# A change to a kernel

A Trainium2 kernel in Tile for eight cores. Each change is traced through the code before it is run; then its result is given, and at the end why.

## The inputs

From the reference program:

~~~python
kernel_name = 'mk_hybrid_d1_jaxref_r8_9d45ff'
~~~

The reference program's inputs, by name, type and shape, before any split over the cores:

~~~text
L0_attn_a_x: bfloat16 [8, 256, 128]
L0_attn_a_norm_scale: bfloat16 [128]
L0_attn_a_in_w: bfloat16 [128, 512]
L0_attn_a_in_b: bfloat16 [512]
L0_attn_a_conv_w: bfloat16 [4, 256]
L0_attn_a_conv_b: bfloat16 [256]
L0_attn_a_xproj_w: bfloat16 [256, 96]
L0_attn_a_dt_w: bfloat16 [64, 256]
L0_attn_a_dt_b: bfloat16 [256]
L0_attn_a_A_log: bfloat16 [256, 16]
L0_attn_a_D: bfloat16 [256]
L0_attn_a_out_w: bfloat16 [256, 128]
L0_attn_a_out_b: bfloat16 [128]
L0_attn_b_W_uv: bfloat16 [128, 640]
L0_attn_b_b_uv: bfloat16 [640]
L0_attn_b_gamma: bfloat16 [2, 128]
L0_attn_b_beta: bfloat16 [2, 128]
L0_attn_b_W_out: bfloat16 [256, 128]
L0_attn_b_b_out: bfloat16 [128]
L0_ffn_router_w: bfloat16 [128, 8]
L0_ffn_w_gate: bfloat16 [8, 128, 352]
L0_ffn_w_up: bfloat16 [8, 128, 352]
L0_ffn_w_down: bfloat16 [8, 352, 128]
~~~

## The kernel

This version passes the check below.

~~~python
import concourse.bass as bass
import concourse.tile as tile
from concourse import mybir
F32 = mybir.dt.float32
BF = mybir.dt.bfloat16
ACT = mybir.ActivationFunctionType
ALU = mybir.AluOpType
P = 128
T = 256
H = 128
I = 256
N = 16
R = 64
K = 4
E = 8
INTER = 352
NT = E * INTER // P
SILU_SET = "silu_and_others"
EXP_SET = "natural_log_exp_and_others"
def input_shard_spec():
    return {"L0_attn_a_x": (("core_a", "core_b", "hbm"), None, None)}
def mixed_tiles():
    res = []
    for e in range(1, E):
        if (e * INTER) % P:
            res.append(((e * INTER) // P, e, (e * INTER) % P))
    return res
class Moe:
    def __init__(self, net, tag, src, dtype):
        self.net, self.tag, self.src = net, tag, src
        self.res = net.t([P, H], dtype, "res_" + tag)
        self.dW = net.t([P, E, P], BF, "dW_" + tag)
        self.xs = net.t([P, E, P], BF, "xs_" + tag)
        self.hd = net.t([P, NT, P], BF, "hid_" + tag)
        self.sg = net.t([P, NT, P], BF, "sg_" + tag)
        self.po, self.pu = None, {}
    def norm(self):
        net, nc, tag = self.net, self.net.nc, self.tag
        self.mv, self.rs = net.stats(self.src[:], tag)
        self.xc = net.t([P, H], F32, "xc_" + tag)
        nc.vector.tensor_scalar(out=self.xc[:], in0=self.src[:], scalar1=self.mv[:, 0:1], scalar2=None, op0=ALU.subtract)
    def evac(self, eng, out, in_):
        if eng is self.net.nc.scalar:
            self.net.act(out, in_, ACT.Copy)
        else:
            eng.tensor_copy(out=out, in_=in_)
    def route(self, eng):
        net = self.net
        xcT = net.t([P, P], F32, "xcT_" + self.tag)
        pt = net.bank("T")
        net.mm(pt[:, :P], self.xc[:], net.identf[:], True, True)
        self.evac(eng, xcT[:], pt[:, :P])
        self.pr = net.bank("ACC")
        net.mm(self.pr[:, :E], xcT[:], net.routerf[:], True, True)
    def scale(self):
        net = self.net
        self.xn = net.t([P, H], BF, "xn_" + self.tag)
        net.nc.vector.tensor_scalar(out=self.xn[:], in0=self.xc[:], scalar1=self.rs[:], scalar2=None, op0=ALU.mult)
    def transpose(self, eng):
        net = self.net
        self.xT = net.t([P, P], BF, "xT_" + self.tag)
        pt = net.bank("T")
        net.mm(pt[:, :P], self.xn[:], net.ident[:], True, True)
        self.evac(eng, self.xT[:], pt[:, :P])
    def top2(self):
        net, nc, tag, pr = self.net, self.net.nc, self.tag, self.pr
        top = net.t([P, 8], F32, "top" + tag)
        nmid = net.t([P, 1], F32, "nmid" + tag)
        self.d = net.t([P, E], F32, "d" + tag)
        self.sel = net.t([P, E], F32, "sel" + tag)
        nc.vector.max(out=top[:], in_=pr[:, :E])
        nc.vector.tensor_scalar(out=nmid[:], in0=top[:, 0:1], scalar1=top[:, 1:2], scalar2=0.5, op0=ALU.add, op1=ALU.mult)
        nc.vector.tensor_scalar(out=self.d[:], in0=pr[:, :E], scalar1=nmid[:], scalar2=None, op0=ALU.subtract)
        nc.vector.tensor_scalar(out=self.sel[:], in0=pr[:, :E], scalar1=top[:, 1:2], scalar2=0.5, op0=ALU.is_ge, op1=ALU.mult)
        net.act(self.d[:], self.d[:], ACT.Tanh, scale=self.rs[:])
    def weights(self):
        net = self.net
        self.we = net.t([P, E], F32, "we" + self.tag)
        net.nc.vector.scalar_tensor_tensor(out=self.we[:], in0=self.d[:], scalar=1.0, in1=self.sel[:], op0=ALU.add, op1=ALU.mult)
    def spread(self):
        for e in range(0, E, 4):
            self.net.diag(self.dW[:, e : e + 4], self.we[:, e : e + 4], 4)
    def experts(self, k):
        net, es = self.net, slice(4 * k, 4 * k + 4)
        pxs = net.bank("T")
        net.mm(pxs[:], self.xn[:], self.dW[:, es].rearrange("p e t -> p (e t)"), True, True)
        net.act(self.xs[:, es].rearrange("p e t -> p (e t)"), pxs[:], ACT.Copy)
    def gate(self, k):
        net, w = self.net, min(4, NT - 4 * k)
        wgf = net.wg[:].rearrange("p e i -> p (e i)")
        pg = net.bank("A")
        for q in range(w):
            net.mm(pg[:, q * P : (q + 1) * P], wgf[:, (4 * k + q) * P : (4 * k + q + 1) * P], self.xT[:], True, True)
        net.act(self.sg[:, 4 * k : 4 * k + w].rearrange("p g t -> p (g t)"), pg[:, : w * P], ACT.Silu)
    def up(self, k):
        net, w = self.net, min(4, NT - 4 * k)
        wuf = net.wu[:].rearrange("p e i -> p (e i)")
        pu = self.pu[k] = net.bank("B")
        for q in range(w):
            gg = 4 * k + q
            o = pu[:, q * P : (q + 1) * P]
            if gg in net.mixed:
                e, _, z = net.mixed[gg]
                net.mm(o, net.wuz[:, z, 0], self.xs[:, e - 1], True, False)
                net.mm(o, net.wuz[:, z, 1], self.xs[:, e], False, True)
            else:
                net.mm(o, wuf[:, gg * P : (gg + 1) * P], self.xs[:, gg * P // INTER], True, True)
    def hid(self, k):
        w = min(4, NT - 4 * k)
        gs = slice(4 * k, 4 * k + w)
        self.net.nc.vector.tensor_tensor(out=self.hd[:, gs].rearrange("p g t -> p (g t)"), in0=self.pu.pop(k)[:, : w * P],
                                         in1=self.sg[:, gs].rearrange("p g t -> p (g t)"), op=ALU.mult)
    def down(self, k):
        net = self.net
        if k == 0:
            self.po = net.bank("ACC")
        for g in range(4 * k, min(4 * k + 4, NT)):
            net.mm(self.po[:, :H], self.hd[:, g], net.wd[:, g], g == 0, g == NT - 1)
    def finish(self):
        self.net.nc.vector.tensor_tensor(out=self.res[:], in0=self.po[:, :H], in1=self.src[:], op=ALU.add)
class Gau:
    def __init__(self, net, s, src):
        self.net, self.s, self.src = net, s, src
        self.tag, self.ts = f"g{s}", slice(s * P, (s + 1) * P)
    def norm(self):
        self.mv, self.rs = self.net.stats(self.src[:], self.tag)
    def scale(self):
        net = self.net
        self.xn = net.t([P, H], BF, "xn_" + self.tag)
        net.nc.vector.tensor_scalar(out=self.xn[:], in0=self.src[:], scalar1=self.mv[:, 0:1], scalar2=self.rs[:],
                                    op0=ALU.subtract, op1=ALU.mult)
    transpose, evac = Moe.transpose, Moe.evac
    def qk(self):
        net, nc, g = self.net, self.net.nc, self.net.gbf
        base = net.t([P, P], BF, "base" + self.tag)
        pb = net.bank("T")
        net.mm(pb[:, :P], net.buv[:, 512:640], net.ones[:, :P], True, False)
        net.mm(pb[:, :P], net.wuv[:, 512:640], self.xT[:], False, True)
        net.act(base[:], pb[:, :P], ACT.Silu)
        nc.vector.tensor_scalar(out=net.kT[:, self.ts], in0=base[:], scalar1=g[:, 1:2], scalar2=g[:, 3:4], op0=ALU.mult, op1=ALU.add)
        nc.vector.tensor_scalar(out=net.qT[:, self.ts], in0=base[:], scalar1=g[:, 0:1], scalar2=g[:, 2:3], op0=ALU.mult, op1=ALU.add)
    def vu(self):
        net = self.net
        pv = net.bank("T")
        net.mm(pv[:, :256], net.ones[:, :P], net.buv[:, 256:512], True, False)
        net.mm(pv[:, :256], self.xT[:], net.wuv[:, 256:512], False, True)
        net.act(net.v[:, self.s], pv[:, :256], ACT.Silu)
        pu = net.bank("T")
        for c in range(2):
            cs = slice(c * P, (c + 1) * P)
            net.mm(pu[:, cs], net.buv[:, cs], net.ones[:, :P], True, False)
            net.mm(pu[:, cs], net.wuv[:, cs], self.xT[:], False, True)
        net.act(net.u[:, :, self.ts], pu[:, :T].rearrange("p (c t) -> p c t", c=2), ACT.Silu)
class Attn:
    def __init__(self, net, s, g):
        self.net, self.s, self.src, self.ts = net, s, g.src, g.ts
        self.res = net.t([P, H], F32, f"x3_{s}")
    def scores(self):
        net, nc = self.net, self.net.nc
        psc = net.bank("B")
        for j in range(2):
            net.mm(psc[:, j * P : (j + 1) * P], net.kT[:, j * P : (j + 1) * P], net.qT[:, self.ts], True, True)
        rl = net.t([P, 2 * P], BF, f"rl{self.s}")
        self.sq = net.t([P, 2, P], BF, f"sq{self.s}")
        if self.s == 0:
            nc.vector.tensor_scalar(out=rl[:], in0=psc[:, :T], scalar1=0.0, scalar2=None, op0=ALU.max)
        else:
            net.act(rl[:], psc[:, :T], ACT.Relu)
        nc.vector.tensor_tensor(out=self.sq[:].rearrange("p j n -> p (j n)"), in0=rl[:], in1=rl[:], op=ALU.mult)
    def apply(self):
        net = self.net
        pa = net.bank("A")
        for c in range(2):
            for j in range(2):
                net.mm(pa[:, c * P : (c + 1) * P], net.v[:, j, c * P : (c + 1) * P], self.sq[:, j], j == 0, j == 1)
        self.ua = net.t([P, 2, P], BF, f"ua{self.s}")
        net.nc.vector.tensor_tensor(out=self.ua[:], in0=pa[:, :T].rearrange("p (c t) -> p c t", c=2),
                                    in1=net.u[:, :, self.ts], op=ALU.mult)
    def out(self):
        net = self.net
        po = net.bank("ACC")
        net.mm(po[:, :H], net.ones[:, :P], net.b_out[:], True, False)
        for c in range(2):
            net.mm(po[:, :H], self.ua[:, c], net.w_out[:, c], False, c == 1)
        net.nc.vector.tensor_tensor(out=self.res[:], in0=po[:, :H], in1=self.src[:], op=ALU.add)
class Net:
    def __init__(self, tc, ins, out, sb, pools):
        self.tc, self.nc, self.ins, self.out = tc, tc.nc, ins, out
        self.sb, self.pools = sb, pools
    def t(self, shape, dtype, name, **kw):
        return self.sb.tile(shape, dtype, name=name, **kw)
    def bank(self, tag):
        return self.pools[tag].tile([P, 512], F32, name="ps_" + tag)
    def mm(self, out, lhsT, rhs, start, stop):
        return self.nc.tensor.matmul(out, lhsT=lhsT, rhs=rhs, start=start, stop=stop)
    def act(self, out, in_, func, **kw):
        return self.nc.scalar.activation(out=out, in_=in_, func=func, **kw)
    def diag(self, out, col, n):
        self.nc.gpsimd.affine_select(out=out, in_=col.unsqueeze(2).broadcast_to([P, n, P]), pattern=[[0, n], [-1, P]],
                                     base=0, channel_multiplier=1, compare_op=ALU.is_equal, fill=0.0)
    def consts(self):
        nc = self.nc
        warm = self.t([P, 512], BF, "warm")
        nc.vector.memset(warm[:], 1.0)
        self.mhalf = self.t([P, 1], F32, "mhalf")
        nc.vector.memset(self.mhalf[:], -0.5)
        self.ones = self.t([1, T], BF, "ones")
        nc.vector.memset(self.ones[:], 1.0)
        self.xT = self.t([P, K - 1 + T], BF, "xT")
        nc.vector.memset(self.xT[:, : K - 1], 0.0)
        self.b5 = self.t([K + 1, I], BF, "b5")
        nc.vector.memset(self.b5[:], 1.0)
        self.aall = self.t([P, 4, 4, 4, P], F32, "aall")
        nc.vector.memset(self.aall[:].rearrange("p a b c t -> p (a b c) t")[:, :, 0:1], 0.0)
        self.ident = self.t([P, P], BF, "ident")
        nc.gpsimd.memset(self.ident[:], 1.0)
        nc.gpsimd.affine_select(out=self.ident[:], in_=self.ident[:], pattern=[[-1, P]], base=0,
                                channel_multiplier=1, compare_op=ALU.is_equal, fill=0.0)
        self.identf = self.t([P, P], F32, "identf")
        nc.gpsimd.tensor_copy(out=self.identf[:], in_=self.ident[:])
        self.mask = self.t([K + 1, T], BF, "mask")
        nc.gpsimd.memset(self.mask[:], 1.0)
        nc.gpsimd.affine_select(out=self.mask[:], in_=self.mask[:], pattern=[[1, T]], base=1 - K,
                                channel_multiplier=1, compare_op=ALU.is_ge, fill=0.0)
        wb = self.bank("B")
        for _ in range(10):
            self.mm(wb[:], warm[:, :P], warm[:], True, True)
    def loads(self):
        nc, i, t = self.nc, self.ins, self.t
        sp, aq, pq = nc.sync, nc.scalar, nc.gpsimd
        row = lambda ap: ap.rearrange("(o i) -> o i", o=1)
        self.x = [t([P, H], BF, f"x{s}") for s in range(2)]
        self.in_w = t([P, 2 * I], BF, "in_w")
        self.convw_bc = t([P, K, I], BF, "convw_bc")
        self.alog = t([P, 2, N], BF, "alog")
        self.xproj = t([P, 2, R + 2 * N], BF, "xproj")
        self.dt_w = t([R, I], BF, "dt_w")
        self.nscale = t([P, 1], BF, "nscale")
        self.c5 = t([K + 1, I], BF, "c5")
        self.dt_b = t([1, I], BF, "dt_b")
        self.dcol = t([P, 2], BF, "dcol")
        self.in_bg = t([1, I], BF, "in_bg")
        sp.dma_start(out=self.x[0][:], in_=i["L0_attn_a_x"][0, 0:P, :])
        aq.dma_start(out=self.in_w[:, :I], in_=i["L0_attn_a_in_w"][:, :I])
        sp.dma_start(out=self.x[1][:], in_=i["L0_attn_a_x"][0, P:T, :])
        aq.dma_start(out=self.convw_bc[:], in_=i["L0_attn_a_conv_w"][:, :].partition_broadcast(P))
        sp.dma_start(out=self.alog[:], in_=i["L0_attn_a_A_log"][:, :].rearrange("(c p) n -> p c n", p=P))
        pq.dma_start(out=self.nscale[:], in_=i["L0_attn_a_norm_scale"][:].rearrange("(p o) -> p o", o=1))
        sp.dma_start(out=self.xproj[:], in_=i["L0_attn_a_xproj_w"][:, :].rearrange("(c p) r -> p c r", p=P))
        sp.dma_start(out=self.dt_w[:], in_=i["L0_attn_a_dt_w"][:, :])
        sp.dma_start(out=self.c5[:K], in_=i["L0_attn_a_conv_w"][:, :])
        sp.dma_start(out=self.b5[:K], in_=i["L0_attn_a_in_b"][:I].partition_broadcast(K))
        sp.dma_start(out=self.c5[K:], in_=row(i["L0_attn_a_conv_b"][:]))
        sp.dma_start(out=self.dt_b[:], in_=row(i["L0_attn_a_dt_b"][:]))
        sp.dma_start(out=self.in_w[:, I:], in_=i["L0_attn_a_in_w"][:, I:])
        sp.dma_start(out=self.in_bg[:], in_=row(i["L0_attn_a_in_b"][I:]))
        sp.dma_start(out=self.dcol[:], in_=i["L0_attn_a_D"][:].rearrange("(c p) -> p c", p=P))
    def late_loads(self):
        nc, i, t = self.nc, self.ins, self.t
        sp = nc.sync
        row = lambda ap: ap.rearrange("(o i) -> o i", o=1)
        self.out_w = t([P, 2, H], BF, "out_w")
        sp.dma_start(out=self.out_w[:], in_=i["L0_attn_a_out_w"][:, :].rearrange("(c p) h -> p c h", p=P))
        self.out_b = t([1, H], BF, "out_b")
        sp.dma_start(out=self.out_b[:], in_=row(i["L0_attn_a_out_b"][:]))
        self.router = t([P, E], BF, "router")
        sp.dma_start(out=self.router[:], in_=i["L0_ffn_router_w"][:, :])
        self.wg = t([P, E, INTER], BF, "wg")
        self.wu = t([P, E, INTER], BF, "wu")
        self.wd = t([P, NT, H], BF, "wd")
        h2 = E // 2
        for a in range(2):
            es = slice(a * h2, (a + 1) * h2)
            sp.dma_start(out=self.wg[:, es], in_=i["L0_ffn_w_gate"][es].rearrange("e h i -> h e i"))
            sp.dma_start(out=self.wu[:, es], in_=i["L0_ffn_w_up"][es].rearrange("e h i -> h e i"))
        sp.dma_start(out=self.wd[:], in_=i["L0_ffn_w_down"][:, :, :].flatten().rearrange("(n p h) -> p n h", p=P, h=H))
        self.wuv = t([P, 640], BF, "wuv")
        sp.dma_start(out=self.wuv[:], in_=i["L0_attn_b_W_uv"][:, :])
        self.buv = t([1, 640], BF, "buv")
        sp.dma_start(out=self.buv[:], in_=row(i["L0_attn_b_b_uv"][:]))
        self.gb = t([P, 4], BF, "gb")
        sp.dma_start(out=self.gb[:, 0:2], in_=i["L0_attn_b_gamma"][:, :].rearrange("g p -> p g"), allow_slow_non_contiguous=True)
        sp.dma_start(out=self.gb[:, 2:4], in_=i["L0_attn_b_beta"][:, :].rearrange("g p -> p g"), allow_slow_non_contiguous=True)
        self.w_out = t([P, 2, H], BF, "w_out")
        sp.dma_start(out=self.w_out[:], in_=i["L0_attn_b_W_out"][:, :].rearrange("(c p) h -> p c h", p=P))
        self.b_out = t([1, H], BF, "b_out")
        sp.dma_start(out=self.b_out[:], in_=row(i["L0_attn_b_b_out"][:]))
    def stats(self, src, tag, rms=False):
        nc = self.nc
        st = self.t([P, 6], F32, "st_" + tag)
        mv = self.t([P, 2], F32, "mv_" + tag)
        ve = self.t([P, 1], F32, "ve_" + tag)
        rs = self.t([P, 1], F32, "rs_" + tag)
        nc.vector.bn_stats(out=st[:], in_=src)
        nc.vector.bn_aggr(out=mv[:], in_=st[:])
        if rms:
            nc.vector.tensor_scalar(out=ve[:], in0=mv[:, 1:2], scalar1=1.0 + 1e-6, scalar2=1e-11, op0=ALU.mult, op1=ALU.add)
        else:
            nc.vector.tensor_scalar(out=ve[:], in0=mv[:, 1:2], scalar1=1e-5, scalar2=None, op0=ALU.add)
        nc.gpsimd.tensor_tensor(out=rs[:], in0=ve[:], in1=self.mhalf[:], op=ALU.pow)
        return mv, rs
    def mamba_pre(self):
        nc, t, tc = self.nc, self.t, self.tc
        ident, T3 = self.ident, (lambda ap: ap.rearrange("p (c t) -> p c t", c=2))
        nc.scalar.preload_act_table_set(EXP_SET)
        self.a_neg = t([P, 2, N], F32, "a_neg")
        self.act(self.a_neg[:], self.alog[:], ACT.Exp)
        nc.scalar.preload_act_table_set(SILU_SET)
        nsc = t([P, 1], F32, "nsc")
        wk = t([P, K, I], BF, "wk")
        xn = [t([P, H], BF, f"xn_m{s}") for s in range(2)]
        mv, rs = [None] * 2, [None] * 2
        for s in range(2):
            mv[s], rs[s] = self.stats(self.x[s][:], f"m{s}", rms=True)
        nc.vector.tensor_copy(out=nsc[:], in_=self.nscale[:])
        pt = [None] * 2
        for s in range(2):
            nc.vector.tensor_scalar(out=xn[s][:], in0=self.x[s][:], scalar1=mv[s][:, 0:1], scalar2=rs[s][:],
                                    op0=ALU.subtract, op1=ALU.mult)
            pt[s] = self.bank("T")
            self.mm(pt[s][:, :P], xn[s][:], ident[:], True, True)
        def make_wk(c):
            cs = slice(c * P, (c + 1) * P)
            nc.vector.tensor_tensor(out=wk[:, :, cs], in0=self.in_w[:, cs].unsqueeze(1).broadcast_to([P, K, P]),
                                    in1=self.convw_bc[:, :, cs], op=ALU.mult)
        def make_xT(s):
            nc.vector.tensor_scalar(out=self.xT[:, K - 1 + s * P : K - 1 + (s + 1) * P], in0=pt[s][:, :P], scalar1=nsc[:],
                                    scalar2=None, op0=ALU.mult)
        make_wk(0)
        make_xT(0)
        make_wk(1)
        make_xT(1)
        nc.vector.tensor_tensor(out=self.c5[:], in0=self.c5[:], in1=self.b5[:], op=ALU.mult)
        nc.vector.tensor_scalar(out=self.a_neg[:], in0=self.a_neg[:], scalar1=-1.0, scalar2=None, op0=ALU.mult)
        xpT = t([R, 2, P], BF, "xpT")
        px = self.bank("B")
        for c in range(2):
            self.mm(px[:R, c * P : (c + 1) * P], self.xproj[:, c, :R], ident[:], True, True)
        self.act(xpT[:].rearrange("p c i -> p (c i)"), px[:R, :T], ACT.Copy)
        wz = t([P, 2, I], BF, "wz")
        self.conv = conv = t([P, 2, T], BF, "conv")
        self.dA = t([P, 2, N, P], BF, "dA")
        self.dB = t([P, 2, N, P], BF, "dB")
        self.dC = t([P, 2, N, P], BF, "dC")
        for q in range(4):
            self.diag(self.dA[:, 0, 4 * q : 4 * q + 4], self.a_neg[:, 0, 4 * q : 4 * q + 4], 4)
        pc = [None] * 2
        for s in range(2):
            ts = slice(s * P, (s + 1) * P)
            pc[s] = self.bank("A")
            for c in range(2):
                cs = slice(c * P, (c + 1) * P)
                for k in range(K):
                    self.mm(pc[s][:, cs], wk[:, k, cs], self.xT[:, s * P + k : s * P + k + P], k == 0, False)
                self.mm(pc[s][:, cs], self.c5[:, cs], self.mask[:, ts], False, True)
            if s == 0:
                pw = self.bank("B")
                for c in range(2):
                    self.mm(pw[:, c * I : (c + 1) * I], xpT[:, c], self.dt_w[:], True, True)
                self.act(wz[:].rearrange("p c i -> p (c i)"), pw[:], ACT.Copy)
            self.act(conv[:, :, ts], T3(pc[s][:, :T]), ACT.Silu)
        nc.scalar.preload_act_table_set(EXP_SET)
        self.bc = t([P, 2, 2 * N], F32, "bc")
        self.delta = t([P, 2, T], BF, "delta")
        self.dxT = t([P, 2, 2, P], BF, "dxT")
        zm = t([P, 2, T], F32, "zm")
        dx = t([P, 2, T], BF, "dx")
        pz, pb = [None] * 2, [None] * 2
        def z_mm(s):
            ts = slice(s * P, (s + 1) * P)
            pz[s] = self.bank("ACC")
            for c in range(2):
                cs = slice(c * P, (c + 1) * P)
                self.mm(pz[s][:, cs], self.dt_b[:, cs], self.ones[:, :P], True, False)
                for k in range(2):
                    self.mm(pz[s][:, cs], wz[:, k, cs], conv[:, k, ts], False, k == 1)
        def bc_mm(s):
            pb[s] = self.bank("T")
            for c in range(2):
                self.mm(pb[s][:, : 2 * N], conv[:, c, s * P : (s + 1) * P], self.xproj[:, c, R:], c == 0, c == 1)
        def z_min(s, cr):
            ts = slice(s * P, (s + 1) * P)
            nc.vector.tensor_scalar(out=zm[:, cr, ts], in0=T3(pz[s][:, :T])[:, cr], scalar1=30.0, scalar2=None, op0=ALU.min)
        def bc_evac(s):
            nc.vector.tensor_copy(out=self.bc[:, s], in_=pb[s][:, : 2 * N])
        def z_exp(s, cr):
            ts = slice(s * P, (s + 1) * P)
            self.act(zm[:, cr, ts], zm[:, cr, ts], ACT.Exp)
        def z_ln(s, cr):
            ts = slice(s * P, (s + 1) * P)
            self.act(zm[:, cr, ts], zm[:, cr, ts], ACT.Ln, bias=1.0)
        def z_delta(s, cr):
            ts = slice(s * P, (s + 1) * P)
            nc.vector.tensor_tensor(out=self.delta[:, cr, ts], in0=zm[:, cr, ts], in1=T3(pz[s][:, :T])[:, cr], op=ALU.max)
            nc.vector.tensor_tensor(out=dx[:, cr, ts], in0=self.delta[:, cr, ts], in1=conv[:, cr, ts], op=ALU.mult)
        def dx_t(s, c, pd):
            self.mm(pd[:, c * P : (c + 1) * P], dx[:, c, s * P : (s + 1) * P], ident[:], True, True)
        c0, c1, cc = slice(0, 1), slice(1, 2), slice(0, 2)
        z_mm(0)
        bc_mm(0)
        z_mm(1)
        bc_mm(1)
        z_min(0, c0)
        z_min(0, c1)
        bc_evac(0)
        z_min(1, cc)
        bc_evac(1)
        for q in range(4):
            self.diag(self.dB[:, 0, 4 * q : 4 * q + 4], self.bc[:, 0, 4 * q : 4 * q + 4], 4)
        z_exp(0, c0)
        z_ln(0, c0)
        z_exp(0, c1)
        z_ln(0, c1)
        z_exp(1, cc)
        z_delta(0, c0)
        self.expo(0)
        pd = self.bank("T")
        dx_t(0, 0, pd)
        nc.vector.tensor_copy(out=self.dxT[:, 0, 0], in_=pd[:, :P])
        z_delta(0, c1)
        self.dbx(0)
        self.expo(1)
        z_ln(1, cc)
        dx_t(0, 1, pd)
        nc.vector.tensor_copy(out=self.dxT[:, 0, 1], in_=pd[:, P : 2 * P])
        self.dbx(1)
        self.expo(2)
        self.scan(0)
        z_delta(1, cc)
        pd1 = self.bank("T")
        for c in range(2):
            dx_t(1, c, pd1)
        nc.vector.tensor_copy(out=self.dxT[:, 1].rearrange("p c i -> p (c i)"), in_=pd1[:, :T])
        for q in range(4):
            self.diag(self.dA[:, 1, 4 * q : 4 * q + 4], self.a_neg[:, 1, 4 * q : 4 * q + 4], 4)
        self.a0 = a0 = t([P, 2, N], F32, "a0")
        self.ah = t([P, 2, N], BF, "ah")
        dl = t([P, 2], F32, "dl")
        nc.gpsimd.tensor_copy(out=dl[:], in_=self.delta[:, :, P])
        for c in range(2):
            nc.gpsimd.tensor_scalar(out=a0[:, c], in0=self.a_neg[:, c], scalar1=dl[:, c : c + 1], scalar2=None, op0=ALU.mult)
        for q in range(4):
            self.diag(self.dC[:, 0, 4 * q : 4 * q + 4], self.bc[:, 0, N + 4 * q : N + 4 * q + 4], 4)
    def idx(self, j):
        return j // 8, (j // 4) % 2, j % 4
    def expo(self, j):
        s, c, q = self.idx(j)
        pe = self.bank("A")
        for r in range(4):
            self.mm(pe[:, r * P : (r + 1) * P], self.dA[:, c, 4 * q + r], self.delta[:, c, s * P : (s + 1) * P], True, True)
        self.act(self.aall[:, s * 2 + c, q, :, 1:], pe[:].rearrange("p (r t) -> p r t", r=4)[:, :, 1:], ACT.Exp)
    def dbx(self, j):
        s, c, q = self.idx(j)
        pb = self.pb[j] = self.bank("B")
        self.mm(pb[:], self.dxT[:, s, c], self.dB[:, s, 4 * q : 4 * q + 4].rearrange("p n t -> p (n t)"), True, s == 0)
        if s == 1:
            self.mm(pb[:].rearrange("p (r t) -> p r t", r=4)[:, :, 0], self.ident[:], self.ah[:, c, 4 * q : 4 * q + 4], False, True)
    def scan(self, j):
        s, c, q = self.idx(j)
        self.nc.vector.tensor_tensor_scan(
            out=self.h[:, s, c, 4 * q : 4 * q + 4].rearrange("p r t -> p (r t)"),
            data0=self.aall[:, s * 2 + c, q].rearrange("p r t -> p (r t)"),
            data1=self.pb.pop(j)[:], initial=0.0, op0=ALU.mult, op1=ALU.add)
    def carry(self, c):
        self.nc.gpsimd.tensor_tensor(out=self.ah[:, c], in0=self.a0[:, c], in1=self.h[:, 0, c, :, P - 1], op=ALU.mult)
    def tr(self, j):
        s, c, q = self.idx(j)
        ph = self.bank("T")
        for r in range(4):
            self.mm(ph[:, r * P : (r + 1) * P], self.h[:, s, c, 4 * q + r], self.ident[:], True, True)
        hT = self.hT[j] = self.t([P, 4, P], BF, "hT", bufs=4)
        self.act(hT[:].rearrange("p r i -> p (r i)"), ph[:], ACT.Copy)
    def cm(self, j):
        s, c, q = self.idx(j)
        if q == 0:
            self.pys[s, c] = self.bank("ACC")
            self.mm(self.pys[s, c][:, :P], self.dD[:, c], self.conv[:, c, s * P : (s + 1) * P], True, False)
        hT = self.hT.pop(j)
        for r in range(4):
            self.mm(self.pys[s, c][:, :P], hT[:, r], self.dC[:, s, 4 * q + r], False, q == 3 and r == 3)
    def ssm_out(self, s, c):
        ts = slice(s * P, (s + 1) * P)
        self.nc.vector.tensor_tensor(out=self.ssm[:, c, ts], in0=self.pys[s, c][:, :P], in1=self.gate[:, c, ts], op=ALU.mult)
    def gates(self):
        for s in range(2):
            pg = self.bank("T")
            for c in range(2):
                cs = slice(c * P, (c + 1) * P)
                self.mm(pg[:, cs], self.in_w[:, I + c * P : I + (c + 1) * P], self.xT[:, K - 1 + s * P : K - 1 + (s + 1) * P], True, False)
                self.mm(pg[:, cs], self.in_bg[:, cs], self.ones[:, :P], False, True)
            self.act(self.gate[:, :, s * P : (s + 1) * P], pg[:, :T].rearrange("p (c t) -> p c t", c=2), ACT.Silu)
    def out_proj(self, s):
        ts = slice(s * P, (s + 1) * P)
        po = self.bank("ACC")
        self.mm(po[:, :H], self.ones[:, :P], self.out_b[:], True, False)
        for c in range(2):
            self.mm(po[:, :H], self.ssm[:, c, ts], self.out_w[:, c], False, c == 1)
        self.nc.vector.tensor_tensor(out=self.x1[s][:], in0=po[:, :H], in1=self.x[s][:], op=ALU.add)
    def pad_up(self):
        nc = self.nc
        self.mixed = {g: (e, sp, k) for k, (g, e, sp) in enumerate(mixed_tiles())}
        self.wuz = self.t([P, len(self.mixed), 2, P], BF, "wuz")
        nc.gpsimd.memset(self.wuz[:], 0.0)
        wuf = self.wu[:].rearrange("p e i -> p (e i)")
        for g, (e, sp, k) in self.mixed.items():
            nc.gpsimd.tensor_copy(out=self.wuz[:, k, 0, :sp], in_=wuf[:, g * P : g * P + sp])
            nc.gpsimd.tensor_copy(out=self.wuz[:, k, 1, sp:], in_=wuf[:, g * P + sp : (g + 1) * P])
    def gau_consts(self):
        nc, t = self.nc, self.t
        self.gbf = t([P, 4], F32, "gbf")
        nc.gpsimd.tensor_copy(out=self.gbf[:], in_=self.gb[:])
        nc.gpsimd.tensor_scalar(out=self.gbf[:, 0:1], in0=self.gbf[:, 0:1], scalar1=1.0 / T, scalar2=None, op0=ALU.mult)
        nc.gpsimd.tensor_scalar(out=self.gbf[:, 2:3], in0=self.gbf[:, 2:3], scalar1=1.0 / T, scalar2=None, op0=ALU.mult)
        self.routerf = t([P, E], F32, "routerf")
        nc.gpsimd.tensor_copy(out=self.routerf[:], in_=self.router[:])
        self.qT = t([P, T], BF, "qT")
        self.kT = t([P, T], BF, "kT")
        self.v = t([P, 2, 256], BF, "v")
        self.u = t([P, 2, T], BF, "u")
    def run(self):
        with self.tc.manual_schedule(engines={mybir.EngineType.PE, mybir.EngineType.Activation, mybir.EngineType.DVE,
                                              mybir.EngineType.Pool}):
            self.body()
    def body(self):
        tc, nc, t = self.tc, self.nc, self.t
        self.pb, self.hT, self.pys = {}, {}, {}
        self.h = t([P, 2, 2, N, P], BF, "h")
        self.ssm = t([P, 2, T], BF, "ssm")
        self.gate = t([P, 2, T], BF, "gate")
        self.dD = t([P, 2, P], BF, "dD")
        self.x1 = [t([P, H], F32, f"x1_{s}") for s in range(2)]
        self.consts()
        self.loads()
        self.late_loads()
        self.mamba_pre()
        m0, m1 = Moe(self, "f00", self.x1[0], F32), Moe(self, "f01", self.x1[1], F32)
        for k in range(7):
            if k:
                self.scan(k)
            self.expo(2 * k + 3)
            if k < 6:
                self.expo(2 * k + 4)
            self.dbx(k + 2)
            if k == 1:
                for q in range(4):
                    self.diag(self.dB[:, 1, 4 * q : 4 * q + 4], self.bc[:, 1, 4 * q : 4 * q + 4], 4)
                self.diag(self.dD[:], self.dcol[:], 2)
            if k == 2:
                self.act(self.a0[:], self.a0[:], ACT.Exp)
            if k == 3:
                self.carry(0)
            if k == 4:
                for q in range(4):
                    self.diag(self.dC[:, 1, 4 * q : 4 * q + 4], self.bc[:, 1, N + 4 * q : N + 4 * q + 4], 4)
        nc.scalar.preload_act_table_set(SILU_SET)
        self.gates()
        tr, cm = self.tr, self.cm
        self.scan(7)
        self.carry(1)
        self.pad_up()
        self.gau_consts()
        tr(0), self.dbx(9), tr(1), cm(0), tr(2)
        self.scan(8)
        self.dbx(10), cm(1), tr(3), cm(2), tr(4)
        self.scan(9)
        self.dbx(11), cm(3), tr(5), cm(4), tr(6)
        self.scan(10)
        self.ssm_out(0, 0)
        self.dbx(12), cm(5), tr(7), cm(6), tr(8), cm(7)
        self.scan(11)
        self.ssm_out(0, 1)
        self.out_proj(0)
        m0.norm()
        self.dbx(13), cm(8), tr(9)
        m0.route(nc.scalar)
        self.scan(12)
        m0.scale()
        self.dbx(14), tr(10), cm(9)
        m0.transpose(nc.scalar)
        tr(11), cm(10)
        self.scan(13)
        m0.top2()
        self.dbx(15), cm(11), m0.gate(0), m0.gate(1), tr(12)
        self.scan(14)
        self.ssm_out(1, 0)
        m0.weights()
        m0.spread()
        m0.gate(2), m0.gate(3)
        cm(12), tr(13)
        m0.experts(0)
        cm(13), tr(14), m0.gate(4)
        self.scan(15)
        m0.experts(1)
        m0.up(0), m0.up(1)
        m0.hid(0)
        cm(14), tr(15), m0.gate(5)
        m0.hid(1)
        m0.up(2), cm(15)
        m0.hid(2)
        self.ssm_out(1, 1)
        self.out_proj(1)
        m1.norm()
        m0.up(3)
        m1.route(nc.scalar)
        m0.hid(3)
        m1.scale()
        m0.up(4), m1.transpose(nc.scalar), m0.down(0), m0.down(1), m0.down(2)
        m0.hid(4)
        m1.top2()
        m0.up(5), m1.gate(0), m1.gate(1), m0.down(3)
        m0.hid(5)
        m1.weights()
        m1.spread()
        m1.gate(2), m1.gate(3), m0.down(4)
        m1.experts(0)
        m0.down(5)
        m0.finish()
        g0, g1 = Gau(self, 0, m0.res), Gau(self, 1, m1.res)
        m1.up(0), m1.gate(4)
        m1.experts(1)
        g0.norm()
        m1.hid(0)
        g0.scale()
        m1.up(1), g0.transpose(nc.vector), m1.up(2), m1.gate(5)
        m1.hid(1)
        g0.qk()
        m1.hid(2)
        m1.up(3), g0.vu(), m1.down(0), m1.down(1), m1.up(4)
        m1.hid(3)
        m1.down(2), m1.up(5)
        m1.hid(4)
        m1.down(3)
        m1.hid(5)
        m1.down(4), m1.down(5)
        m1.finish()
        g1.norm()
        g1.scale()
        g1.transpose(nc.vector)
        g1.qk()
        g1.vu()
        a = [Attn(self, s, g) for s, g in enumerate((g0, g1))]
        a[0].scores(), a[1].scores()
        a[0].apply(), a[1].apply()
        a[0].out(), a[1].out()
        m0, m1 = Moe(self, "f10", a[0].res, BF), Moe(self, "f11", a[1].res, BF)
        m0.norm()
        m0.route(nc.scalar)
        m0.scale()
        m0.transpose(nc.vector)
        m1.norm()
        m0.top2()
        m1.scale()
        m0.weights()
        m0.spread()
        m0.gate(0), m0.gate(1), m0.experts(0), m0.gate(2), m0.up(0), m0.up(1)
        m0.hid(0)
        m1.route(nc.scalar)
        m0.experts(1), m0.gate(3), m0.up(2)
        m0.hid(1)
        m1.top2()
        m1.transpose(nc.scalar)
        m0.up(3), m0.gate(4), m0.down(0)
        m0.hid(2)
        m1.weights()
        m1.spread()
        m0.up(4), m0.gate(5), m0.down(1)
        m0.hid(3)
        m0.up(5), m1.gate(0), m0.down(2), m1.experts(0)
        m0.hid(4)
        m1.up(0), m1.gate(1), m0.down(3)
        m0.hid(5)
        m1.up(1), m1.gate(2), m0.down(4)
        m1.hid(0)
        m0.down(5)
        m0.finish()
        m1.experts(1)
        for q in range(1, 6):
            if q + 1 < 6:
                m1.up(q + 1)
            if q + 2 < 6:
                m1.gate(q + 2)
            m1.hid(q)
            m1.down(q - 1)
        m1.down(5)
        m1.finish()
        x4 = [m0.res, m1.res]
        every = [t([P, 8, H], BF, f"every{s}") for s in range(2)]
        with tc.collective(replica_groups=[list(range(8))], shared_outs=[e[:] for e in every], sems=2) as cc:
            for s in range(2):
                cc.remote_dma_broadcast_einops(every[s][:], x4[s][:], remote_sem=cc.sems[s], repeat="R p f -> S p R f")
            for s in range(2):
                cc.wait_inc(cc.sems[s], 16, acquire=[every[s][:]])
        for s in range(2):
            nc.sync.dma_start(out=self.out[:, s * P : (s + 1) * P, :].rearrange("r p h -> p r h"), in_=every[s][:])
def kernel(tc: tile.TileContext, ins: dict, outs: list) -> None:
    ps = bass.MemoryType.PSUM
    with tc.tile_pool(name="sb", bufs=1) as sb, \
         tc.tile_pool(name="psA", bufs=2, space=ps) as psA, tc.tile_pool(name="psB", bufs=2, space=ps) as psB, \
         tc.tile_pool(name="psC", bufs=2, space=ps) as psC, tc.tile_pool(name="psT", bufs=2, space=ps) as psT:
        Net(tc, ins, outs[0], sb, {"A": psA, "B": psB, "ACC": psC, "T": psT}).run()
~~~

## The check

Each version is built for the chip and then run in the instruction-level simulator with its race detector on. The run must end, and the outputs must be finite and agree with the reference within bounds. A version can fail by a data race, a semaphore race, a deadlock, NaN or inf, wrong values, a read of memory that it has not written, or a refusal by the build. The simulator fills memory that was never written with NaN and refuses most reads of bytes that still belong to an earlier tile. Tile gives a tile its slot at its first write; tiles of one tag take their slots in the order in which the code first writes them, while other ready work may be reordered; a deadlock over slots is found when the kernel is built.

## Change 1, to the kernel above

~~~diff
--- before.py
+++ after.py
@@ -200,31 +200,31 @@
                                      base=0, channel_multiplier=1, compare_op=ALU.is_equal, fill=0.0)
     def consts(self):
         nc = self.nc
-        warm = self.t([P, 512], BF, "warm")
-        nc.vector.memset(warm[:], 1.0)
+        self.warm = self.t([P, P], BF, "warm")
+        nc.vector.memset(self.warm[:], 1.0)
         self.mhalf = self.t([P, 1], F32, "mhalf")
         nc.vector.memset(self.mhalf[:], -0.5)
         self.ones = self.t([1, T], BF, "ones")
         nc.vector.memset(self.ones[:], 1.0)
         self.xT = self.t([P, K - 1 + T], BF, "xT")
         nc.vector.memset(self.xT[:, : K - 1], 0.0)
-        self.b5 = self.t([K + 1, I], BF, "b5")
-        nc.vector.memset(self.b5[:], 1.0)
         self.aall = self.t([P, 4, 4, 4, P], F32, "aall")
         nc.vector.memset(self.aall[:].rearrange("p a b c t -> p (a b c) t")[:, :, 0:1], 0.0)
         self.ident = self.t([P, P], BF, "ident")
         nc.gpsimd.memset(self.ident[:], 1.0)
         nc.gpsimd.affine_select(out=self.ident[:], in_=self.ident[:], pattern=[[-1, P]], base=0,
                                 channel_multiplier=1, compare_op=ALU.is_equal, fill=0.0)
-        self.identf = self.t([P, P], F32, "identf")
-        nc.gpsimd.tensor_copy(out=self.identf[:], in_=self.ident[:])
+        self.busy(7)
+    def consts2(self):
+        nc = self.nc
         self.mask = self.t([K + 1, T], BF, "mask")
         nc.gpsimd.memset(self.mask[:], 1.0)
         nc.gpsimd.affine_select(out=self.mask[:], in_=self.mask[:], pattern=[[1, T]], base=1 - K,
                                 channel_multiplier=1, compare_op=ALU.is_ge, fill=0.0)
+    def busy(self, n):
         wb = self.bank("B")
-        for _ in range(10):
-            self.mm(wb[:], warm[:, :P], warm[:], True, True)
+        for _ in range(n):
+            self.mm(wb[:].rearrange("p (a b) -> p a b", a=4), self.warm[:], self.warm[:].unsqueeze(1).broadcast_to([P, 4, P]), True, True)
     def loads(self):
         nc, i, t = self.nc, self.ins, self.t
         sp, aq, pq = nc.sync, nc.scalar, nc.gpsimd
@@ -237,20 +237,22 @@
         self.dt_w = t([R, I], BF, "dt_w")
         self.nscale = t([P, 1], BF, "nscale")
         self.c5 = t([K + 1, I], BF, "c5")
+        self.b5 = t([K + 1, I], BF, "b5")
+        nc.vector.memset(self.b5[:], 1.0)
         self.dt_b = t([1, I], BF, "dt_b")
         self.dcol = t([P, 2], BF, "dcol")
         self.in_bg = t([1, I], BF, "in_bg")
+        pq.dma_start(out=self.nscale[:], in_=i["L0_attn_a_norm_scale"][:].rearrange("(p o) -> p o", o=1))
+        pq.dma_start(out=self.c5[:K], in_=i["L0_attn_a_conv_w"][:, :])
+        pq.dma_start(out=self.b5[:K], in_=i["L0_attn_a_in_b"][:I].partition_broadcast(K))
+        pq.dma_start(out=self.c5[K:], in_=row(i["L0_attn_a_conv_b"][:]))
         sp.dma_start(out=self.x[0][:], in_=i["L0_attn_a_x"][0, 0:P, :])
         aq.dma_start(out=self.in_w[:, :I], in_=i["L0_attn_a_in_w"][:, :I])
         sp.dma_start(out=self.x[1][:], in_=i["L0_attn_a_x"][0, P:T, :])
         aq.dma_start(out=self.convw_bc[:], in_=i["L0_attn_a_conv_w"][:, :].partition_broadcast(P))
         sp.dma_start(out=self.alog[:], in_=i["L0_attn_a_A_log"][:, :].rearrange("(c p) n -> p c n", p=P))
-        pq.dma_start(out=self.nscale[:], in_=i["L0_attn_a_norm_scale"][:].rearrange("(p o) -> p o", o=1))
         sp.dma_start(out=self.xproj[:], in_=i["L0_attn_a_xproj_w"][:, :].rearrange("(c p) r -> p c r", p=P))
         sp.dma_start(out=self.dt_w[:], in_=i["L0_attn_a_dt_w"][:, :])
-        sp.dma_start(out=self.c5[:K], in_=i["L0_attn_a_conv_w"][:, :])
-        sp.dma_start(out=self.b5[:K], in_=i["L0_attn_a_in_b"][:I].partition_broadcast(K))
-        sp.dma_start(out=self.c5[K:], in_=row(i["L0_attn_a_conv_b"][:]))
         sp.dma_start(out=self.dt_b[:], in_=row(i["L0_attn_a_dt_b"][:]))
         sp.dma_start(out=self.in_w[:, I:], in_=i["L0_attn_a_in_w"][:, I:])
         sp.dma_start(out=self.in_bg[:], in_=row(i["L0_attn_a_in_b"][I:]))
@@ -309,12 +311,8 @@
         nsc = t([P, 1], F32, "nsc")
         wk = t([P, K, I], BF, "wk")
         xn = [t([P, H], BF, f"xn_m{s}") for s in range(2)]
-        mv, rs = [None] * 2, [None] * 2
-        for s in range(2):
-            mv[s], rs[s] = self.stats(self.x[s][:], f"m{s}", rms=True)
-        nc.vector.tensor_copy(out=nsc[:], in_=self.nscale[:])
-        pt = [None] * 2
-        for s in range(2):
+        mv, rs, pt, pc = [None] * 2, [None] * 2, [None] * 2, [None] * 2
+        def make_xn(s):
             nc.vector.tensor_scalar(out=xn[s][:], in0=self.x[s][:], scalar1=mv[s][:, 0:1], scalar2=rs[s][:],
                                     op0=ALU.subtract, op1=ALU.mult)
             pt[s] = self.bank("T")
@@ -326,17 +324,25 @@
         def make_xT(s):
             nc.vector.tensor_scalar(out=self.xT[:, K - 1 + s * P : K - 1 + (s + 1) * P], in0=pt[s][:, :P], scalar1=nsc[:],
                                     scalar2=None, op0=ALU.mult)
+        def conv_mm(s, c):
+            cs = slice(c * P, (c + 1) * P)
+            for k in range(K):
+                self.mm(pc[s][:, cs], wk[:, k, cs], self.xT[:, s * P + k : s * P + k + P], k == 0, False)
+            self.mm(pc[s][:, cs], self.c5[:, cs], self.mask[:, s * P : (s + 1) * P], False, True)
+        for s in range(2):
+            mv[s], rs[s] = self.stats(self.x[s][:], f"m{s}", rms=True)
+            if s == 0:
+                nc.vector.tensor_copy(out=nsc[:], in_=self.nscale[:])
+        self.consts2()
+        make_xn(0)
+        make_xT(0)
         make_wk(0)
-        make_xT(0)
+        make_xn(1)
+        nc.vector.tensor_tensor(out=self.c5[:], in0=self.c5[:], in1=self.b5[:], op=ALU.mult)
         make_wk(1)
+        nc.vector.tensor_scalar(out=self.a_neg[:], in0=self.a_neg[:], scalar1=-1.0, scalar2=None, op0=ALU.mult)
         make_xT(1)
-        nc.vector.tensor_tensor(out=self.c5[:], in0=self.c5[:], in1=self.b5[:], op=ALU.mult)
-        nc.vector.tensor_scalar(out=self.a_neg[:], in0=self.a_neg[:], scalar1=-1.0, scalar2=None, op0=ALU.mult)
         xpT = t([R, 2, P], BF, "xpT")
-        px = self.bank("B")
-        for c in range(2):
-            self.mm(px[:R, c * P : (c + 1) * P], self.xproj[:, c, :R], ident[:], True, True)
-        self.act(xpT[:].rearrange("p c i -> p (c i)"), px[:R, :T], ACT.Copy)
         wz = t([P, 2, I], BF, "wz")
         self.conv = conv = t([P, 2, T], BF, "conv")
         self.dA = t([P, 2, N, P], BF, "dA")
@@ -344,21 +350,20 @@
         self.dC = t([P, 2, N, P], BF, "dC")
         for q in range(4):
             self.diag(self.dA[:, 0, 4 * q : 4 * q + 4], self.a_neg[:, 0, 4 * q : 4 * q + 4], 4)
-        pc = [None] * 2
-        for s in range(2):
-            ts = slice(s * P, (s + 1) * P)
-            pc[s] = self.bank("A")
-            for c in range(2):
-                cs = slice(c * P, (c + 1) * P)
-                for k in range(K):
-                    self.mm(pc[s][:, cs], wk[:, k, cs], self.xT[:, s * P + k : s * P + k + P], k == 0, False)
-                self.mm(pc[s][:, cs], self.c5[:, cs], self.mask[:, ts], False, True)
-            if s == 0:
-                pw = self.bank("B")
-                for c in range(2):
-                    self.mm(pw[:, c * I : (c + 1) * I], xpT[:, c], self.dt_w[:], True, True)
-                self.act(wz[:].rearrange("p c i -> p (c i)"), pw[:], ACT.Copy)
-            self.act(conv[:, :, ts], T3(pc[s][:, :T]), ACT.Silu)
+        px, pw = self.bank("B"), self.bank("ACC")
+        pc[0], pc[1] = self.bank("A"), self.bank("A")
+        conv_mm(0, 0)
+        for c in range(2):
+            self.mm(px[:R, c * P : (c + 1) * P], self.xproj[:, c, :R], ident[:], True, True)
+        self.act(xpT[:].rearrange("p c i -> p (c i)"), px[:R, :T], ACT.Copy)
+        conv_mm(0, 1)
+        self.act(conv[:, :, :P], T3(pc[0][:, :T]), ACT.Silu)
+        for c in range(2):
+            self.mm(pw[:, c * I : (c + 1) * I], xpT[:, c], self.dt_w[:], True, True)
+        nc.vector.tensor_copy(out=wz[:].rearrange("p c i -> p (c i)"), in_=pw[:])
+        conv_mm(1, 0)
+        conv_mm(1, 1)
+        self.act(conv[:, :, P:], T3(pc[1][:, :T]), ACT.Silu)
         nc.scalar.preload_act_table_set(EXP_SET)
         self.bc = t([P, 2, 2 * N], F32, "bc")
         self.delta = t([P, 2, T], BF, "delta")
@@ -407,32 +412,40 @@
         bc_evac(1)
         for q in range(4):
             self.diag(self.dB[:, 0, 4 * q : 4 * q + 4], self.bc[:, 0, 4 * q : 4 * q + 4], 4)
+        for q in range(4):
+            self.diag(self.dA[:, 1, 4 * q : 4 * q + 4], self.a_neg[:, 1, 4 * q : 4 * q + 4], 4)
         z_exp(0, c0)
+        z_exp(0, c1)
         z_ln(0, c0)
-        z_exp(0, c1)
         z_ln(0, c1)
         z_exp(1, cc)
+        self.busy(5)
         z_delta(0, c0)
+        z_delta(0, c1)
         self.expo(0)
         pd = self.bank("T")
         dx_t(0, 0, pd)
         nc.vector.tensor_copy(out=self.dxT[:, 0, 0], in_=pd[:, :P])
-        z_delta(0, c1)
+        self.expo(1)
+        pd1 = self.bank("T")
+        dx_t(0, 1, pd1)
         self.dbx(0)
-        self.expo(1)
-        z_ln(1, cc)
-        dx_t(0, 1, pd)
-        nc.vector.tensor_copy(out=self.dxT[:, 0, 1], in_=pd[:, P : 2 * P])
         self.dbx(1)
         self.expo(2)
+        z_ln(1, cc)
         self.scan(0)
+        nc.vector.tensor_copy(out=self.dxT[:, 0, 1], in_=pd1[:, P : 2 * P])
+        self.expo(3)
+        self.expo(4)
+        self.scan(1)
         z_delta(1, cc)
-        pd1 = self.bank("T")
+        self.dbx(2)
+        pd2 = self.bank("T")
         for c in range(2):
-            dx_t(1, c, pd1)
-        nc.vector.tensor_copy(out=self.dxT[:, 1].rearrange("p c i -> p (c i)"), in_=pd1[:, :T])
-        for q in range(4):
-            self.diag(self.dA[:, 1, 4 * q : 4 * q + 4], self.a_neg[:, 1, 4 * q : 4 * q + 4], 4)
+            dx_t(1, c, pd2)
+        nc.vector.tensor_copy(out=self.dxT[:, 1].rearrange("p c i -> p (c i)"), in_=pd2[:, :T])
+        self.expo(5)
+        self.expo(6)
         self.a0 = a0 = t([P, 2, N], F32, "a0")
         self.ah = t([P, 2, N], BF, "ah")
         dl = t([P, 2], F32, "dl")
@@ -441,6 +454,8 @@
             nc.gpsimd.tensor_scalar(out=a0[:, c], in0=self.a_neg[:, c], scalar1=dl[:, c : c + 1], scalar2=None, op0=ALU.mult)
         for q in range(4):
             self.diag(self.dC[:, 0, 4 * q : 4 * q + 4], self.bc[:, 0, N + 4 * q : N + 4 * q + 4], 4)
+        self.identf = t([P, P], F32, "identf")
+        nc.gpsimd.tensor_copy(out=self.identf[:], in_=self.ident[:])
     def idx(self, j):
         return j // 8, (j // 4) % 2, j % 4
     def expo(self, j):
@@ -465,7 +480,7 @@
         self.nc.gpsimd.tensor_tensor(out=self.ah[:, c], in0=self.a0[:, c], in1=self.h[:, 0, c, :, P - 1], op=ALU.mult)
     def tr(self, j):
         s, c, q = self.idx(j)
-        ph = self.bank("T")
+        ph = self.bank("AT"[j % 2])
         for r in range(4):
             self.mm(ph[:, r * P : (r + 1) * P], self.h[:, s, c, 4 * q + r], self.ident[:], True, True)
         hT = self.hT[j] = self.t([P, 4, P], BF, "hT", bufs=4)
@@ -483,7 +498,7 @@
         self.nc.vector.tensor_tensor(out=self.ssm[:, c, ts], in0=self.pys[s, c][:, :P], in1=self.gate[:, c, ts], op=ALU.mult)
     def gates(self):
         for s in range(2):
-            pg = self.bank("T")
+            pg = self.bank("A")
             for c in range(2):
                 cs = slice(c * P, (c + 1) * P)
                 self.mm(pg[:, cs], self.in_w[:, I + c * P : I + (c + 1) * P], self.xT[:, K - 1 + s * P : K - 1 + (s + 1) * P], True, False)
@@ -529,80 +544,80 @@
         self.gate = t([P, 2, T], BF, "gate")
         self.dD = t([P, 2, P], BF, "dD")
         self.x1 = [t([P, H], F32, f"x1_{s}") for s in range(2)]
+        self.loads()
         self.consts()
-        self.loads()
         self.late_loads()
         self.mamba_pre()
         m0, m1 = Moe(self, "f00", self.x1[0], F32), Moe(self, "f01", self.x1[1], F32)
-        for k in range(7):
-            if k:
-                self.scan(k)
-            self.expo(2 * k + 3)
-            if k < 6:
-                self.expo(2 * k + 4)
-            self.dbx(k + 2)
-            if k == 1:
+        nx = 7
+        for k in range(2, 8):
+            self.scan(k)
+            self.dbx(k + 1)
+            for _ in range(2 if k % 2 else 3):
+                if nx < 16:
+                    self.expo(nx)
+                    nx += 1
+            if k == 2:
+                self.act(self.a0[:], self.a0[:], ACT.Exp)
                 for q in range(4):
                     self.diag(self.dB[:, 1, 4 * q : 4 * q + 4], self.bc[:, 1, 4 * q : 4 * q + 4], 4)
                 self.diag(self.dD[:], self.dcol[:], 2)
-            if k == 2:
-                self.act(self.a0[:], self.a0[:], ACT.Exp)
             if k == 3:
                 self.carry(0)
             if k == 4:
                 for q in range(4):
                     self.diag(self.dC[:, 1, 4 * q : 4 * q + 4], self.bc[:, 1, N + 4 * q : N + 4 * q + 4], 4)
-        nc.scalar.preload_act_table_set(SILU_SET)
-        self.gates()
+            if k == 5:
+                nc.scalar.preload_act_table_set(SILU_SET)
+                self.gates()
+        assert nx == 16
         tr, cm = self.tr, self.cm
-        self.scan(7)
         self.carry(1)
         self.pad_up()
         self.gau_consts()
-        tr(0), self.dbx(9), tr(1), cm(0), tr(2)
+        tr(0), tr(1)
         self.scan(8)
-        self.dbx(10), cm(1), tr(3), cm(2), tr(4)
+        self.dbx(9), cm(0), tr(2), cm(1), tr(3), tr(4)
         self.scan(9)
-        self.dbx(11), cm(3), tr(5), cm(4), tr(6)
+        self.dbx(10), cm(2), cm(3), tr(5), cm(4), tr(6)
         self.scan(10)
         self.ssm_out(0, 0)
-        self.dbx(12), cm(5), tr(7), cm(6), tr(8), cm(7)
+        self.dbx(11), cm(5), tr(7), cm(6), tr(8), cm(7)
         self.scan(11)
         self.ssm_out(0, 1)
         self.out_proj(0)
         m0.norm()
-        self.dbx(13), cm(8), tr(9)
+        self.dbx(12), cm(8), tr(9)
         m0.route(nc.scalar)
         self.scan(12)
         m0.scale()
-        self.dbx(14), tr(10), cm(9)
+        self.dbx(13), tr(10), cm(9)
         m0.transpose(nc.scalar)
         tr(11), cm(10)
         self.scan(13)
         m0.top2()
-        self.dbx(15), cm(11), m0.gate(0), m0.gate(1), tr(12)
+        self.dbx(14), cm(11), m0.gate(0), tr(12), m0.gate(1)
         self.scan(14)
         self.ssm_out(1, 0)
         m0.weights()
         m0.spread()
-        m0.gate(2), m0.gate(3)
-        cm(12), tr(13)
+        self.dbx(15), cm(12), tr(13), m0.gate(2)
         m0.experts(0)
-        cm(13), tr(14), m0.gate(4)
+        cm(13), tr(14)
         self.scan(15)
+        m0.up(0)
+        m0.hid(0)
         m0.experts(1)
-        m0.up(0), m0.up(1)
-        m0.hid(0)
-        cm(14), tr(15), m0.gate(5)
+        cm(14), m0.gate(3), tr(15), m0.up(1)
         m0.hid(1)
-        m0.up(2), cm(15)
-        m0.hid(2)
+        cm(15), m0.gate(4), m0.up(2)
         self.ssm_out(1, 1)
         self.out_proj(1)
+        m0.hid(2)
         m1.norm()
-        m0.up(3)
+        m0.up(3), m0.gate(5)
+        m0.hid(3)
         m1.route(nc.scalar)
-        m0.hid(3)
         m1.scale()
         m0.up(4), m1.transpose(nc.scalar), m0.down(0), m0.down(1), m0.down(2)
         m0.hid(4)
@@ -611,19 +626,19 @@
         m0.hid(5)
         m1.weights()
         m1.spread()
-        m1.gate(2), m1.gate(3), m0.down(4)
+        m0.down(4), m1.gate(2), m0.down(5)
         m1.experts(0)
-        m0.down(5)
         m0.finish()
         g0, g1 = Gau(self, 0, m0.res), Gau(self, 1, m1.res)
-        m1.up(0), m1.gate(4)
+        m1.up(0), m1.gate(3)
         m1.experts(1)
         g0.norm()
         m1.hid(0)
         g0.scale()
-        m1.up(1), g0.transpose(nc.vector), m1.up(2), m1.gate(5)
+        m1.up(1), g0.transpose(nc.scalar), m1.up(2), m1.gate(4)
         m1.hid(1)
         g0.qk()
+        m1.gate(5)
         m1.hid(2)
         m1.up(3), g0.vu(), m1.down(0), m1.down(1), m1.up(4)
         m1.hid(3)
@@ -637,9 +652,9 @@
         g1.scale()
         g1.transpose(nc.vector)
         g1.qk()
-        g1.vu()
         a = [Attn(self, s, g) for s, g in enumerate((g0, g1))]
         a[0].scores(), a[1].scores()
+        g1.vu()
         a[0].apply(), a[1].apply()
         a[0].out(), a[1].out()
         m0, m1 = Moe(self, "f10", a[0].res, BF), Moe(self, "f11", a[1].res, BF)
@@ -647,33 +662,33 @@
         m0.route(nc.scalar)
         m0.scale()
         m0.transpose(nc.vector)
+        m0.gate(0)
+        m0.top2()
         m1.norm()
-        m0.top2()
-        m1.scale()
         m0.weights()
         m0.spread()
-        m0.gate(0), m0.gate(1), m0.experts(0), m0.gate(2), m0.up(0), m0.up(1)
+        m1.route(nc.scalar)
+        m1.scale()
+        m0.gate(1), m0.experts(0), m1.transpose(nc.vector), m0.up(0), m0.up(1), m0.experts(1), m0.gate(2)
+        m1.top2()
         m0.hid(0)
-        m1.route(nc.scalar)
-        m0.experts(1), m0.gate(3), m0.up(2)
+        m1.weights()
+        m1.spread()
+        m0.up(2), m0.gate(3)
         m0.hid(1)
-        m1.top2()
-        m1.transpose(nc.scalar)
         m0.up(3), m0.gate(4), m0.down(0)
         m0.hid(2)
-        m1.weights()
-        m1.spread()
+        m1.experts(0)
         m0.up(4), m0.gate(5), m0.down(1)
         m0.hid(3)
-        m0.up(5), m1.gate(0), m0.down(2), m1.experts(0)
+        m0.up(5), m1.gate(0), m0.down(2)
         m0.hid(4)
-        m1.up(0), m1.gate(1), m0.down(3)
+        m1.up(0), m1.gate(1), m0.down(3), m1.experts(1)
         m0.hid(5)
         m1.up(1), m1.gate(2), m0.down(4)
         m1.hid(0)
         m0.down(5)
         m0.finish()
-        m1.experts(1)
         for q in range(1, 6):
             if q + 1 < 6:
                 m1.up(q + 1)
~~~

### Trace

Step 1. Hunks in order.
- `consts`: `warm` becomes `self.warm` [128,128]; `b5`, `identf` and `mask` leave; `busy(7)` uses tag B.
- `loads`: `b5` and its memset arrive; the `c5`/`b5` DMAs move to the Pool queue; `loads()` now runs before `consts()`.
- `mamba_pre`: `make_xn`/`conv_mm` helpers; `pw` moves to ACC and its copy to VectorE; `dA[:, 1]` is built earlier; `busy(5)`; expo 0–6, dbx 0–2, scans 0–1; `pd`, `pd1`, `pd2` on T; `identf` at the end.
- `tr` alternates A and T; `gates` uses A.
- `body`: loop k=2..7 with counter `nx`; dbx runs one ahead; the MoE, Gau and Attn calls are reordered.

Step 2. Moved constants: is anything read before it is written? `b5` is set to 1.0 over all 5 rows, then the DMA overwrites rows 0–3, so row 4 stays 1.0. `c5[:K]` and `c5[K:]` cover 5 rows, and `c5 *= b5` precedes the first `conv_mm`. `row` is defined at the top of `loads`. `mhalf` is written in `consts`, before the stats `pow`. `mask` is written in `consts2()`, before `conv_mm`. `identf` is first read in `m0.route`, long after `mamba_pre` ends. `nsc` is copied at s == 0, before `make_xT(0)`. Pool issuing plain DMAs is the SWDGE path. All reads have a writer.

Step 3. `busy`: is the operand legal? `wb` viewed with a=4 is [128,4,128]; the rhs is `warm` broadcast to [128,4,128] with a step of 0; lhsT is [128,128]. That is 512 fp32 columns, 2 KiB, one bank. Dim 0 still steps partitions, and the later dims are element steps along the partition, which is the operand form the Trainium skill's SBUF page gives. All elements of `warm` are set. `wb` is never read, so its slot frees after its last matmul.

Step 4. Convolution. `conv_mm(0, c)` reads `xT` columns 0..130 (k=3 ends at 3+128); columns 0–2 are zeroed and 3–130 come from `make_xT(0)`. s=1 reads 128..258, and `make_xT(1)` precedes it. In `pc[0]`, group c=0 finishes with stop before c=1 starts, so clearing the bank's bits at c=1 loses nothing: cleared bits keep the data. The px matmuls between them use another bank. `pw[:]` is 512 columns, matching `wz` 2×256; VectorE may read PSUM, and z_mm comes after the copy.

Step 5. Softplus and scan start. `z_exp`, `z_ln` and `z_delta` keep their order for each part of `zm`; for s=1 it is exp, ln after expo(2), then delta. expo(0) reads `delta[:, 0, :P]` and `dA[:, 0]`, both written. Does expo(4), c=1, have its data? `dA[:, 1]` is filled before `z_exp`, after the negation of `a_neg`, and `z_delta(0, c1)` precedes expo(0). expo(8) needs delta for s=1, written before `mamba_pre` ends. `dx_t(0, 1, pd1)` writes columns 128..255, and the copy reads `pd1[:, P : 2 * P]`. Its result is first used by dbx(4), since dbx 0–3 have c=0.

Step 6. Loop by hand. nx starts at 7. k=2: 7,8,9. k=3: 10,11. k=4: 12,13,14. k=5: 15. So nx is 16 and the assert holds. SILU is preloaded at k=5 after expo(15), the last Exp; `a0` was exponentiated at k=2. `carry(0)` at k=3 follows scan(3), so all four h quarters of c=0 exist. dbx(8) at k=7 reads `ah[:, 0]` and `dB[:, 1]` (k=2). `carry(1)` follows scan(7) and precedes dbx(12). scan(k) always has dbx(k) and expo(k) before it, k=2 included: dbx(2) and expo(2) are in `mamba_pre`.

Step 7. Could slots deadlock? The four compute engines follow code order, so a cycle needs a first write while two older tiles of that tag still have later accesses.
- B: wb, px, wb, dbx(0), dbx(1); dbx(2) follows scan(0); dbx(3) follows scan(1); later dbx(j) follows scan(j-1). `up(0)` follows scan(15).
- T: pt0 is read by `make_xT(0)`, pt1 by `make_xT(1)`, pb0/pb1 by `bc_evac`; pd is drained before pd1 is written, pd1 before pd2. Every later T tile is drained at once.
- A: pc0 and pc1, then expo, `gates`, even `tr`, `gate` and `apply`, each drained at once.
- ACC: pw ends before pz0; pz0 and pz1 end before `pys[0,0]`. cm(4) opens the second while the first awaits `ssm_out(0, 0)`. `out_proj(0)` opens after `ssm_out(0, 1)`. cm(8) and `m0.pr` make two; `top2` frees one, and `ssm_out(1, 0)` comes before cm(12).
No place has a third live tile.

Step 8. `hT`, four slots: tr0, tr1; cm0, tr2, cm1, tr3, tr4 gives {2,3,4}, three live. After cm2, cm3, tr5, cm4, tr6 it is {5,6}; at tr11 it is {10,11}. The peak is three. Each tr(j) follows its scan: tr(8) after scan(10), tr(12) after scan(13), tr(13) after scan(14), tr(15) after scan(15).

Step 9. MoE order, first layer. Tile 11 starts at 1408 = 4·352, so `up(2)` needs `experts(1)`. m0: experts(1) stands before up(1) and up(2); gates 0–5 each precede their hid. m1: experts(1) after up(0), up(2) later; gate(4) and gate(5) before hid(4) and hid(5). ACC: `m1.pr` and `m0.po` are two; `m1.top2` and `m0.finish` come before `m1.down(0)`. B for m1: up1 and up2 are live after hid(0); hid(1) and hid(2) precede up(3); up(5) follows hid(3).

Step 10. Gau and Attn. `g0.transpose(nc.scalar)` uses the borrowed `evac`, which handles ScalarE through `net.act`. `scores` needs `kT` and `qT` of both halves, and both `qk` calls precede it. `g1.vu()` moved later, but `apply`, the reader of `v` and `u`, still follows it.

Step 11. Second layer. `m0.top2` frees its pr before `m1.route`; `m1.top2` precedes `m0.down(0)`. `m1.xc` comes from `m1.norm`, before route and scale. B: up0 and up1, hid(0), then up(2); hid(1), then up(3); hid(2), up(4); hid(3), up(5); hid(4), `m1.up(0)`; hid(5), `m1.up(1)`; `m1.hid(0)`, then `m1.up(2)` in the loop. `m1.experts(1)` now stands before that, and `m1.spread()` before `m1.experts(0)`. Each down follows its hid.

Step 12. Weighing. Every moved read has its writer earlier in code, no PSUM tag needs a third slot, and the arithmetic is unchanged. The riskiest new accesses are the zero-step rhs of `busy`, whose shapes match in one bank, and dbx running one ahead, closed by scan(j-1) standing before dbx(j). The forecast is a pass.

Verdict before the run: it passes the check (chance of passing: 88 in 100).

### Result

The version passed the check.

## Why change 1 passed

A near version read memory that it had not written, or went out of bounds:

~~~text
concourse.bass_interp.WorkerFailure: Worker process crashed during simulation: 1 (exit code 1), 2 (exit code 1), 3 (exit code 1), 4 (exit code 1), 5 (exit code 1), 6 (exit code 1), 7 (exit code 1), 8 (exit code 1)
Worker 1 raised RuntimeError: Attempt to read data for sbuf tensor dA_235 (id: 59) accessed memory that's uninitialized
(The other workers' errors are in this exception's `raised`, and on stderr.)
~~~

From that version to this one:

~~~diff
--- before.py
+++ after.py
@@ -413,4 +413,6 @@
         for q in range(4):
             self.diag(self.dB[:, 0, 4 * q : 4 * q + 4], self.bc[:, 0, 4 * q : 4 * q + 4], 4)
+        for q in range(4):
+            self.diag(self.dA[:, 1, 4 * q : 4 * q + 4], self.a_neg[:, 1, 4 * q : 4 * q + 4], 4)
         z_exp(0, c0)
         z_exp(0, c1)
@@ -445,6 +447,4 @@
         self.expo(5)
         self.expo(6)
-        for q in range(4):
-            self.diag(self.dA[:, 1, 4 * q : 4 * q + 4], self.a_neg[:, 1, 4 * q : 4 * q + 4], 4)
         self.a0 = a0 = t([P, 2, N], F32, "a0")
         self.ah = t([P, 2, N], BF, "ah")
~~~

The easiest place to break was the order of `dA[:, 1]` against the exponent matmuls that change 1 pulls into `mamba_pre`. `idx` gives c = `(j // 4) % 2`, so `expo(4)`, `expo(5)` and `expo(6)` take `self.dA[:, c, 4 * q + r]` with c = 1 as lhsT. What keeps them right is `self.diag(self.dA[:, 1, 4 * q : 4 * q + 4], ...)`, which now stands before `z_exp(0, c0)` and after the negation of `a_neg`.

The near version kept those diags after `self.expo(6)`. Its message says that a read of "dA_235" met memory "that's uninitialized". Only the place of these diags differs between the two versions. The half c = 0 was already filled, so the reader is likely `expo(4)`, though the message names neither slice nor instruction.

The kernel before change 1 had the diags late too, but the last `expo` call in its `mamba_pre` was `self.expo(2)`; `expo(4)` came only in `body`, at k = 0. The deciding rule, from the message and the code: each half must be written earlier in code order than the first matmul that reads it.

The trace in hindsight. The forecast was right. Step 5 decided it: it asked whether expo(4) with c = 1 has its data and closed it with the early fill of `dA[:, 1]`, the very lines in which the near version differs. Step 12 names other accesses as riskiest and leaves this one out. Recounted: `nx` runs 7–9, 10–11, 12–14, 15; live `hT` tiles peak at three of four slots; tile 11 starts at 1408 = 4·352. The result settles the doubts about the zero-step operand of `busy` and about slots, for the build and simulator only; the chip is not run. Step 7 takes code order on the four engines from `manual_schedule`, whose body is not printed.

To carry over. When work on one index of a tile is moved earlier, compute from the index formula which slices each moved call reads, and check that the writer of every such slice, not only of the tile's first half, still comes before it.
